# A change to a kernel

A Trainium2 kernel in raw Bass. Each change is traced through the code before it is run; then its result is given, and at the end why.

## The inputs

From the reference program:

~~~python
kernel_name = 'mk_prb_d2_jaxref_r8_f87a5e'
~~~

The reference program's inputs, by name, type and shape:

~~~text
L0_attn_token_embeddings: float32 [2, 1024, 128]
L0_attn_splat_positions: float32 [64, 128]
L0_attn_splat_log_scales: float32 [64]
L0_attn_splat_amplitudes: float32 [64]
L0_attn_Wv: float32 [128, 128]
L0_attn_Wo: float32 [128, 128]
L0_ffn_ln1_w: float32 [128]
L0_ffn_ln1_b: float32 [128]
L0_ffn_w_qkv: float32 [128, 384]
L0_ffn_w_proj: float32 [128, 128]
L0_ffn_ln2_w: float32 [128]
L0_ffn_ln2_b: float32 [128]
L0_ffn_gate_w: float32 [128, 8]
L0_ffn_gate_b: float32 [8]
L0_ffn_w1: float32 [8, 128, 512]
L0_ffn_w2: float32 [8, 512, 128]
L1_attn_Wq: float32 [128, 128]
L1_attn_Wk: float32 [128, 128]
L1_attn_Wv: float32 [128, 128]
L1_attn_Wkp: float32 [128, 128]
L1_attn_Wo: float32 [128, 128]
L1_attn_gamma: float32 [128]
L1_attn_beta: float32 [128]
L1_ffn_w_red: float32 [128, 16]
L1_ffn_wg: float32 [8, 16]
L1_ffn_w1: float32 [8, 128, 512]
L1_ffn_b1: float32 [8, 512]
L1_ffn_w2: float32 [8, 512, 128]
L1_ffn_b2: float32 [8, 128]
~~~

## The kernel

This version passes the check below. Parts that the changes do not touch are left out, as marked.

~~~python
from contextlib import ExitStack
import concourse.bass as bass
from concourse import mybir
F32 = mybir.dt.float32
BF16 = mybir.dt.bfloat16
I32 = mybir.dt.int32
ALU = mybir.AluOpType
ACT = mybir.ActivationFunctionType
X = mybir.AxisListType.X
P = 128
D = 128
B, T = 2, 1024
N = B * T
NT = N // P
CH = 512
NCH = N // CH
H, DK = 16, 8
S = 64
E = 8
HID = 512
FT = HID // P
LN_EPS = 1e-5
SPLAT_EPS = 1e-8
SCALE = float(DK) ** -0.5
HG = 4
NG = H // HG
GROUPS = B * NG
SPLITS = 3
KQ = SPLITS * SPLITS * DK
KX = KQ + SPLITS
RING = 3
MT = T // P
QH = T // CH
STEPS = QH * MT
UNITS = HG * MT
MTILES = NT + E
ER = 3
DI = D + 1
XR = 2 * ER
FIRST_TILE = {"m0": 0, "m1": MTILES}
LOOP_FROM = {"m0": 4, "m1": 10}
EW = HID + FT * D
EWB = EW + FT
W = 16
TB = 16
WIN = W + TB
NB = T // TB
PADT = T + W
ARENA = 27648
MOE0 = 8224
SC, MX, MXN, YB = 0, 4, 3, 7
AHEAD = 3
BIG = -1.0e30
PEEL, BODY, VRING = 2, 6, 6
WRING = 3
BLOCKS = B * NB
def chain(ins, steps):
    ins.then_inc(steps.sem, 1)
    steps.n += 1
    steps.eng.wait_ge(steps.sem, steps.base() + steps.n)
class Steps:
    def __init__(self, eng, sem):
        self.eng, self.sem, self.n, self.loop, self.per = eng, sem, 0, None, 0
    def base(self):
        return 0 if self.loop is None else self.loop * self.per
    def enter(self, i, per):
        self.loop, self.per, self.start = i, per, self.n
    def leave(self, times):
        assert self.n - self.start == self.per, (self.n - self.start, self.per)
        self.n += (times - 1) * self.per
        self.loop = None
def tile_loop(eng, step, tag):
    lo, hi = FIRST_TILE[tag] + LOOP_FROM[tag], FIRST_TILE[tag] + MTILES - 2
    assert (hi - lo) % XR == 0
    with eng.Fori(lo // XR, lo // XR + (hi - lo) // XR) as turn:
        for u in range(lo % XR, lo % XR + XR):
            step(turn, u)
def two_layers(nc, a, out):
    with ExitStack() as ctx:
        build(nc, ctx, a, out)
def build(nc, ctx, a, out):
    def sb(name, shape, dt=F32):
        return ctx.enter_context(nc.sbuf_tensor(name, shape, dt))
    def dram(name, shape, dt=F32):
        return nc.dram_tensor(name, shape, dt, kind="Internal").ap()
    sems = {}
    def sem(name):
        if name not in sems:
            sems[name] = ctx.enter_context(nc.semaphore(name))
        return sems[name]
    ps = ctx.enter_context(nc.psum_tensor("ps", [P, 8, CH], F32))
    x_tok = sb("x_tok", [P, NT, D])
    xn_tok = sb("xn_tok", [P, NT, D])
    moe_tok = sb("moe_tok", [P, NT, D])
    tmp_rows = sb("tmp_tok", [P, NT, DI])
    tmp_tok = tmp_rows[:, :, 0:D]
    xnT = sb("xnT", [P, N])
    hT = sb("hT", [P, N])
# ... lines 99 to 101 left out
    eps = sb("eps", [P, 1])
    rows = {}
    for name in ("L1_attn_gamma", "L1_attn_beta"):
        rows[name] = sb("row_" + name, [P, D])
    lncol = {}
    for name in ("L0_ffn_ln1_w", "L0_ffn_ln1_b", "L0_ffn_ln2_w", "L0_ffn_ln2_b"):
# ... lines 108 to 144 left out
    Yraw, at = carve(at, [P, NG, N])
    Vtok = tmp_tok
    Ytok1 = hT[:].rearrange("p (t d) -> p t d", d=D)
    mxh = sb("mx_halves", [P, UNITS, 2])
# ... lines 149 to 173 left out
    earlier = sb("earlier", [P, P], BF16)
# ... lines 175 to 226 left out
        def __init__(self, eng, tag, copy, affine=None):
            self.eng, self.tag, self.copy, self.affine = eng, tag, copy, affine
        def weights(self, turn, u):
            n = turn * XR + u
            if isinstance(n, int) and n == FIRST_TILE[self.tag]:
                self.eng.wait_ge(sem(f"{self.tag}_experts_ready"), 1)
                self.eng.wait_ge(sem(f"{self.tag}_weights"), 16 * (1 + E + (self.tag == "m1")))
            width = EWB if self.tag == "m1" else EW
            e = self.eng.value_load(tile_expert[0:1, bass.ds(n, 1)], min_val=0, max_val=E - 1)
            self.copy(wcur[:, u % ER, 0:width], wall[:, bass.ds(e, 1), 0:width].rearrange("p o w -> p (o w)")) \
                .then_inc(sem("tile_w_ready"), 1)
        def transposed(self, turn, u):
            self.eng.wait_ge(sem("tile_xsT_in_psum"), turn * XR + (u + 1))
            (self.affine or self.copy)(xsT[:, u % ER, :], ps[:, 0, 0:P]).then_inc(sem("tile_xsT_ready"), 1)
        def results(self, turn, u):
            n, s = turn * XR + u, u % ER
            self.eng.wait_ge(sem("tile_ys_in_psum"), turn * XR + (u + 1))
            if not (isinstance(n, int) and n < ER):
                self.eng.wait_ge(sem(f"tile_ys_stored{s}"), (turn * 2 + u // ER) * 16)
            self.copy(ys[:, s, :], ps[:, 4 + s, 0:D]).then_inc(sem("tile_ys_ready"), 1)
    block = ctx.enter_context(nc.Block())
    @block.sync
    def _(sp):
        def load(dst, src, s):
            sp.dma_start(dst, src).then_inc(sem(s), 16)
        load(x_tok[:], a["L0_attn_token_embeddings"].rearrange("b (n p) d -> p (b n) d", p=P), "x_in")
        for name, t in sqd.items():
            load(t[:], a[name], "w_in")
# ... lines 255 to 261 left out
        load(splat_amp[:], a["L0_attn_splat_amplitudes"].rearrange("(s o) -> s o", o=1), "splat_in")
        for name, t in rows.items():
            load(t[:], a[name].partition_broadcast(P), "rows_in")
        load(gate_b[:], a["L0_ffn_gate_b"].partition_broadcast(P), "rows_in")
        load(wproj[:], a["L0_ffn_w_proj"], "w_in")
        sp.wait_ge(sem("numbers_ready"), 1)
        for tag in FIRST_TILE:
            load(xs_d[tag].rearrange("(k p) d -> p k d", p=P), empty_rows, "slots_cleared")
        sp.wait_ge(sem("parts_ready"), NCH)
        load(qs_d.rearrange("s d t -> d s t"), parts[:, 0], "q_parts_stored")
        def load_q(G, slot):
            b, g = G // NG, G % NG
            for h in range(HG):
                for i in range(SPLITS):
                    v = qs_d[i, bass.ds((g * HG + h) * DK, DK), bass.ds(b * T, T)]
                    load(Qs[i * SPLITS * DK:(i + 1) * SPLITS * DK, slot, h * T:(h + 1) * T],
                         v.unsqueeze(0).broadcast_to([SPLITS, DK, T]), f"stack_in{slot}")
        def load_k(G, slot):
            b, g = G // NG, G % NG
            for h in range(HG):
                v = ks_d[bass.ds(g * HG + h, 1), :, bass.ds(b * T, T)]
                load(Ks[0:KQ, slot, h * T:(h + 1) * T], v.broadcast_to([SPLITS, SPLITS * DK, T]), f"stack_in{slot}")
        def store_max(G, slot):
            sp.wait_ge(sem("max_rows_ready"), G + 1)
            load(Qs[KQ:KX, slot, :], mxrow[:], f"maxrow_in{slot}")
# ... lines 287 to 298 left out
        def group(G, slot, prefetch=True):
            store_max(G + 1, (slot + 1) % RING)
            if prefetch:
                sp.wait_ge(sem("scores_done"), (G + 1) * STEPS * 2)
                load_q(G + RING, slot)
                load_k(G + RING, slot)
        for G in range(GROUPS - 1):
            group(G, G % RING, prefetch=G + RING < GROUPS)
        def expert_weights(tag, w1_d, w2_d, b1_d=None):
            load(wall[:, :, 0:HID], w1_d.rearrange("e d f -> d e f"), f"{tag}_weights")
            for e in range(E):
                load(wall[:, e, HID:EW].rearrange("p (f d) -> p f d", d=D),
                     w2_d[e].rearrange("(f p) d -> p f d", p=P), f"{tag}_weights")
            if b1_d is not None:
                load(wall[:, :, EW:EWB], b1_d.rearrange("p (e f) -> p e f", f=FT), f"{tag}_weights")
        def expert_tiles(tag, dst):
            n0 = FIRST_TILE[tag]
            def load_tile(turn, u):
                if not (isinstance(turn, int) and turn * XR + u < XR):
                    sp.wait_ge(sem(f"tile_ys_stored{u % ER}"), (turn * 2 + (u - XR) // ER + 1) * 16)
                load(xs[:, u % XR, :], xs_d[tag][bass.ds((turn * XR + u - n0) * P, P), :], f"tile_xs_in{u % XR}")
# ... lines 320 to 327 left out
            for c in range(NCH):
                v = slice(4 * c, 4 * c + 4)
                load(dst[:, v, :], ys_d[tag][0:N, :].rearrange("(n p) d -> p n d", p=P)[:, v, :], f"results_in{c}")
        sp.wait_ge(sem("scores_done"), GROUPS * STEPS * 2)
        expert_weights("m0", a["L0_ffn_w1"], a["L0_ffn_w2"])
        expert_tiles("m0", tmp_tok)
        for name, t in w1m.items():
            load(t[:], a[f"L1_{name}_T"], "w_l1")
# ... lines 336 to 341 left out
        for b in range(B):
            load(v_pad[b, 0:W, :], zero_rows[0:W, :], "v_stored")
            load(v_pad[b, W:PADT, :].rearrange("(n p) d -> p n d", p=P), tmp_tok[:, b * MT:(b + 1) * MT, :],
                 "v_stored")
        sp.wait_ge(sem("v_stored"), 64)
        def window(n, b, blk, slot):
            if not (isinstance(n, int) and n < VRING):
                sp.wait_ge(sem("vdiag_ready"), n - VRING + 1)
            src = v_pad[b, bass.ds(blk * TB, WIN), :]
            load(vwin[:, slot, :], src.unsqueeze(0).broadcast_to([HG, WIN, D]), f"window{slot}")
        for n in range(VRING):
            window(n, n % B, n // B, n)
# ... lines 354 to 360 left out
        for c in range(NCH):
            sp.wait_ge(sem("final"), c + 1)
            load(out.rearrange("b (n p) d -> p (b n) d", p=P)[:, 4 * c:4 * c + 4], x_tok[:, 4 * c:4 * c + 4], "stored")
        sp.wait_ge(sem("stored"), 16 * NCH)
    @block.gpsimd
    def _(pool):
        st = Steps(pool, sem("pool_chain"))
# ... lines 368 to 388 left out
        def scatter_ready(tag):
            pool.wait_ge(sem("slots_cleared"), 2 * 16)
            pool.wait_ge(sem(f"{tag}_slots_ready"), 1)
        def scatter(tag, src, t):
            pool.indirect_dma_start(
                out=xs_d[tag][:, :], out_offset=bass.IndirectOffsetOnAxis(ap=tok_slot[tag][:, t:t + 1], axis=0),
                in_=src[:, t, :], in_offset=None).then_inc(sem(f"{tag}_scattered"), 16)
        def send_results(tag):
            def send(turn, u):
                pool.wait_ge(sem("tile_ys_ready"), turn * XR + (u + 1))
                pool.indirect_dma_start(
                    out=ys_d[tag][:, :],
                    out_offset=bass.IndirectOffsetOnAxis(ap=xs[:, u % XR, D:DI].bitcast(I32), axis=0),
                    in_=ys[:, u % ER, :], in_offset=None).then_inc(sem(f"tile_ys_stored{u % ER}"), 16)
            for n in range(FIRST_TILE[tag], FIRST_TILE[tag] + MTILES):
                send(n // XR, n % XR)
        def values(G, slot):
            if not (isinstance(G, int) and G < RING):
                pool.wait_ge(sem("pv_done"), (G - RING + 1) * STEPS)
            b, g = G // NG, G % NG
            src = Vtok[:, bass.ds(b * MT, MT), bass.ds(g * HG * DK, HG * DK)]
            pool.tensor_copy(Vg[:, slot, :, :, 0:DK], src.rearrange("p m (h d) -> p m h d", d=DK)) \
                .then_inc(sem("vg_ready"), 1)
        pool.wait_ge(sem("v_tok_ready"), 1)
        for G in range(GROUPS):
            values(G, G % RING)
        def keep(m, pattern, base, mult, op=ALU.is_ge, fill=0.0):
            chain(pool.affine_select(out=m, in_=m, compare_op=op, fill=fill, base=base, pattern=pattern,
                                     channel_multiplier=mult), st)
# ... lines 418 to 447 left out
        def diagonals(n, b, blk, slot, turn):
            three = slot % WRING
            if not (isinstance(n, int) and n < WRING):
                pool.wait_ge(sem("win_scores"), n - 2)
            src = kpT[:, b, bass.ds(blk * TB, WIN)]
            pool.tensor_tensor(kdiag[:, three], src.unsqueeze(1).broadcast_to([P, H, WIN]),
                               head_rows[:].unsqueeze(2).broadcast_to([P, H, WIN]), ALU.mult) \
                .then_inc(sem("kdiag_ready"), 1)
# ... lines 456 to 468 left out
        SOLO = (NT + BODY - 1) // BODY
# ... lines 470 to 482 left out
    def _(act):
        def evacuate(dst, after, ready, affine=None):
            kw = {} if affine is None else {"scale": lncol[affine + "_w"][:], "bias": lncol[affine + "_b"][:]}
            for c in range(NCH):
                act.wait_ge(sem(after), c + 1)
                act.activation(dst[:, c * CH:(c + 1) * CH], ps[:, c, :], ACT.Identity if affine else ACT.Copy,
                               **kw).then_inc(sem(ready), 1)
        def std(n):
            act.wait_ge(sem("ln_var"), n)
            act.activation(col[:, 4, :], col[:, 3, :], ACT.Sqrt, bias=eps[:], scale=1.0 / D) \
                .then_inc(sem("ln_std"), 1)
# ... lines 494 to 507 left out
        def take_y(half):
            G = half // QH
            act.wait_ge(sem("pv_done"), (half + 1) * MT)
            b, g, col0 = G // NG, G % NG, (G // NG) * T + (half % QH) * CH
            act.activation(Yraw[:, g, col0:col0 + CH], ps[:, YB, :], ACT.Copy).then_inc(sem("y_taken"), 1)
# ... lines 513 to 557 left out
        def expert_gelu(tag, n, s, func, bias):
            act.wait_ge(sem("tile_h_in_psum"), n + 1)
            if bias:
                for f in range(FT):
                    last = act.activation(hid[:, s, f, :], ps[:, 1 + s, f * P:(f + 1) * P], func,
                                          bias=wcur[:, s, EW + f:EW + f + 1])
            else:
                last = act.activation(hid[:, s].rearrange("p f m -> p (f m)"), ps[:, 1 + s, :], func)
            last.then_inc(sem("tile_h_ready"), 1)
        def gelus(tag, func, copies=None):
            n0 = FIRST_TILE[tag]
            loop_from = n0 + LOOP_FROM[tag]
            def step(turn, u, copying=False):
                if copying:
                    copies.transposed(turn, u + 1)
                    copies.weights(turn, u + 1)
                expert_gelu(tag, turn * XR + u, u % ER, func, copies is not None)
                if copying and turn * XR + u > n0:
                    copies.results(turn, u - 1)
            if copies:
                copies.transposed(n0 // XR, 0)
                copies.weights(n0 // XR, 0)
            for n in range(n0, loop_from):
                step(n // XR, n % XR, copying=copies is not None)
            tile_loop(act, step, tag)
            for n in range(n0 + MTILES - 2, n0 + MTILES):
                step(n // XR, n % XR)
        gelus("m0", ACT.Gelu_apprx_tanh)
        std(4)
        act.wait_ge(sem("wg_norm2"), 1)
        act.activation(wgs[:, 1:2], wgs[:, 0:1], ACT.Sqrt).then_inc(sem("wg_norm"), 1)
        evacuate(xnT, "xn1T_in_psum", "xn1T_ready")
        for c in range(NCH):
            act.wait_ge(sem("red_in_psum"), c + 1)
            act.activation(redT[:, c * CH:(c + 1) * CH], ps[0:16, 4 + c, :], ACT.Copy).then_inc(sem("red_ready"), 1)
        for c in range(NCH):
            act.wait_ge(sem("v1_in_psum"), c + 1)
            act.activation(tmp_tok[:, 4 * c:4 * c + 4, :], ps[:, c, :].rearrange("p (n d) -> p n d", d=D),
                           ACT.Copy).then_inc(sem("v1_tok_ready"), 1)
        act.wait_ge(sem("gate1_shifted"), 1)
        act.activation(route[:, 3], route[:, 0], ACT.Exp).then_inc(sem("gate1_exp"), 1)
        for w, dst in enumerate((qT, kT, kpT, vT)):
            for c in range(NCH):
                act.wait_ge(sem("qkv1_in_psum"), w * NCH + c + 1)
                if w == 0:
                    v = dst[:, c * CH:(c + 1) * CH]
                else:
                    v = dst[:, c // QH, W + (c % QH) * CH:W + (c % QH + 1) * CH]
                act.activation(v, ps[:, 4 + (w * NCH + c) % 4, :], ACT.Copy) \
                    .then_inc(sem("qkv1_ready" if w else "q1_ready"), 1)
        act.wait_ge(sem("v_stored"), 64)
        act.activation(tmp_tok, xn_tok[:], ACT.Copy).then_inc(sem("xn1_rows_ready"), 1)
        def window_exp(n, two, three):
            act.wait_ge(sem("win_shifted"), n + 1)
            if not (isinstance(n, int) and n < 2):
                act.wait_ge(sem("win_rv"), n - 1)
            act.activation(wprobs[:, two].rearrange("p g s j -> p (g s j)"),
                           ps[:, 2 * three:2 * three + 2, :].rearrange("p a n -> p (a n)"), ACT.Exp, scale=SCALE) \
                .then_inc(sem("win_exp"), 1)
        for n in range(PEEL):
            window_exp(n, n % 2, n % 3)
        with act.Fori(0, (BLOCKS - PEEL) // BODY) as it:
            for u in range(BODY):
                window_exp(it * BODY + (PEEL + u), u % 2, (PEEL + u) % 3)
        gelus("m1", ACT.Gelu, TileCopies(act, "m1", lambda o, i: act.activation(o, i, ACT.Copy)))
        std(5)
    @block.tensor
    def _(pe):
        def transpose_all(src, after, done):
            for t in range(NT):
                if t % 4 == 0:
                    pe.wait_ge(sem(after), t // 4 + 1)
                m = pe.transpose(ps[:, t // 4, (t % 4) * P:(t % 4 + 1) * P], src[:, t, :], ident[:])
                if t % 4 == 3:
                    m.then_inc(sem(done), 1)
        pe.wait_ge(sem("ident_ready"), 2)
        pe.wait_ge(sem("ones_ready"), 1)
        pe.wait_ge(sem("consts_ready"), 1)
        pe.matmul(ps[:, 7, 0:1], earlier[:], ones_bf[:, 0:1], start=True, stop=True) \
            .then_inc(sem("number_in_psum"), 1)
        transpose_all(moe_tok, "h_ready", "hT_in_psum")
        pe.wait_ge(sem("w_in"), 5 * 16)
        def qk_products(w):
            for c in range(NCH):
                if w:
                    pe.wait_ge(sem("parts_ready"), c + 1)
                else:
                    pe.wait_ge(sem("hT_ready"), c + 1)
                pe.matmul(ps[:, c, :], wqkv[:, w * D:(w + 1) * D], hT[:, c * CH:(c + 1) * CH],
                          start=True, stop=True).then_inc(sem("qk_in_psum"), 1)
        qk_products(0)
        for t in range(NT):
            m = pe.matmul(ps[:, 4 + t // 4, (t % 4) * D:(t % 4 + 1) * D], hT[:, t * P:(t + 1) * P],
                          wqkv[:, 2 * D:3 * D], start=True, stop=True)
            if t % 4 == 3:
                m.then_inc(sem("v_in_psum"), 1)
        qk_products(1)
        def max_unit(G, slot, u):
            h, q = u // MT, u % MT
            for half in range(2):
                i = 2 * u + half
                n = G * (UNITS * 2) + i
                if i >= MXN:
                    pe.wait_ge(sem("max_taken"), n - MXN + 1)
                elif not (isinstance(G, int) and G == 0):
                    pe.wait_ge(sem("max_taken"), n if i == 0 else n - MXN)
                if i == 2 and not (isinstance(G, int) and G == 0):
                    pe.wait_ge(sem("max_rows_ready"), G)
                pe.matmul(ps[:, MX + i % MXN, :], Qs[0:KQ, slot, h * T + q * P:h * T + (q + 1) * P],
                          Ks[0:KQ, slot, h * T + half * CH:h * T + (half + 1) * CH], start=True, stop=True) \
                    .then_inc(sem("max_scores"), 1)
        def max_rows(G):
            pe.wait_ge(sem("max_split"), G + 1)
            pe.transpose(ps[0:SPLITS * UNITS, MX + 2, 0:P // 2].bitcast(BF16),
                         mxs[:].rearrange("p s u -> p (s u)"), ident_bf[:]).then_inc(sem("max_rows_in_psum"), 1)
        def await_stack(G, slot, turn):
            pe.wait_ge(sem(f"stack_in{slot}"), (turn + 1) * (16 * HG * (SPLITS + 1)))
        def group(G, slot, turn, more):
            def after(d):
                return (slot + d) % RING, turn + (slot + d) // RING
            pe.wait_ge(sem(f"maxrow_in{slot}"), (turn + 1) * 16)
            for k in range(STEPS + 1):
                n = G * STEPS + k
                half, m = k // MT, k % MT
                for pair in range(2):
                    if k < STEPS:
                        pe.wait_ge(sem("scores_taken"), n * 2 + pair + 1)
                        for h in (2 * pair, 2 * pair + 1):
                            mm = pe.matmul(ps[:, SC + h, :], Ks[0:KX, slot, h * T + m * P:h * T + (m + 1) * P],
                                           Qs[0:KX, slot, h * T + half * CH:h * T + (half + 1) * CH],
                                           start=True, stop=True)
                        mm.then_inc(sem("scores_done"), 1)
                        u = 2 * (k + AHEAD) + pair
                        if u < UNITS and more >= 1:
                            max_unit(G + 1, after(1)[0], u)
                        if u >= UNITS and more >= 2:
                            if u == UNITS:
                                await_stack(G + 2, *after(2))
                            max_unit(G + 2, after(2)[0], u - UNITS)
                if k == STEPS - AHEAD - 1 and more >= 1:
                    max_rows(G + 1)
                if k:
                    j = k - 1
                    pe.wait_ge(sem("scores_taken"), n * 2 + 2)
                    if j == 0:
                        pe.wait_ge(sem("vg_ready"), G + 1)
                    if j % MT == 0:
                        pe.wait_ge(sem("y_taken"), G * QH + (j // MT + 1))
                    for h in range(HG):
                        mm = pe.matmul(ps[32 * h:32 * h + 32, YB, :], Vg[:, slot, j % MT, h, :],
                                       probs[:, j % 2, h, :], start=j % MT == 0, stop=j % MT == MT - 1)
                    mm.then_inc(sem("pv_done"), 1)
        pe.wait_ge(sem("v_tok_ready"), 1)
        pe.wait_ge(sem("parts_ready"), 2 * NCH)
        await_stack(0, 0, 0)
        for u in range(UNITS):
            max_unit(0, 0, u)
        max_rows(0)
        await_stack(1, 1, 0)
        for u in range(2 * AHEAD):
            max_unit(1, 1, u)
        with pe.Fori(0, GROUPS // RING) as it:
            for slot in range(RING):
                group(it * RING + slot, slot, it, 2)
        for G in range(GROUPS // RING * RING, GROUPS):
            group(G, G % RING, G // RING, GROUPS - 1 - G)
        pe.wait_ge(sem("y_taken"), 1 + GROUPS * QH)
        pe.wait_ge(sem("scores_taken"), 2 + GROUPS * STEPS * 2)
        for t in range(NT):
            if t >= 4:
                pe.wait_ge(sem("quotients"), t - 3)
            for g in range(NG):
                m = pe.transpose(ps[:, t % 4, g * P:(g + 1) * P], Yraw[:, g, t * P:(t + 1) * P], ident[:])
            m.then_inc(sem("y_tok_in_psum"), 1)
        for t in range(NT):
            if t % 4 == 0:
                pe.wait_ge(sem("quotients"), t + 4)
            m = pe.transpose(ps[:, 4 + t // 4, (t % 4) * P:(t % 4 + 1) * P], tmp_tok[:, t, :], ident[:])
            if t % 4 == 3:
                m.then_inc(sem("yT_in_psum"), 1)
# ... lines 738 to 744 left out
        pe.wait_ge(sem("msa_done"), 1)
        transpose_all(tmp_tok, "h2_ready", "h2T_in_psum")
        pe.wait_ge(sem("h2T_ready"), NCH)
        for t in range(NT):
            m = pe.matmul(ps[:, 6, t * E:(t + 1) * E], hT[:, t * P:(t + 1) * P], gate_w[:], start=True, stop=True)
        m.then_inc(sem("gate_in_psum"), 1)
        def route_counts(tag, bank):
            pe.wait_ge(sem(f"{tag}_chosen"), 1)
            pe.matmul(ps[:, bank, 0:NT * E], earlier[:], chosen[:].rearrange("p t e -> p (t e)"),
                      start=True, stop=False, skip_group_check=True)
            for t in range(NT):
                m = pe.matmul(ps[:, bank, (t + 1) * E:(NT + 1) * E], ones_bf[:],
                              chosen[:, t, :].unsqueeze(1).broadcast_to([P, NT - t, E]),
                              start=False, stop=t == NT - 1, skip_group_check=True)
            m.then_inc(sem(f"{tag}_counts_in_psum"), 1)
        transpose_all(xn_tok, "xn_ready", "xnT_in_psum")
        pe.wait_ge(sem("splat_scale2"), 1)
        for c in range(NCH):
# ... lines 763 to 777 left out
            def turned(turn, u):
                n = turn * XR + u
                pe.wait_ge(sem(f"tile_xs_in{u % XR}"), (turn + (u // XR + 1)) * 16)
                if not (isinstance(n, int) and n == 0):
                    pe.wait_ge(sem("tile_xsT_ready"), n)
                pe.transpose(ps[:, 0, 0:P], xs[:, u % XR, 0:D], ident[:]).then_inc(sem("tile_xsT_in_psum"), 1)
            def hidden(turn, u):
                pe.wait_ge(sem("tile_xsT_ready"), turn * XR + (u + 1))
                pe.wait_ge(sem("tile_w_ready"), turn * XR + (u + 1))
                for f in range(FT):
                    m = pe.matmul(ps[:, 1 + u % ER, f * P:(f + 1) * P], wcur[:, u % ER, f * P:(f + 1) * P],
                                  xsT[:, u % ER, :], start=True, stop=True)
                m.then_inc(sem("tile_h_in_psum"), 1)
# ... lines 791 to 803 left out
            def step(turn, u, first=False, last=False):
                if not last:
                    turned(turn, u + 1)
                hidden(turn, u)
                if not first:
                    results(turn, u - 1)
# ... lines 810 to 821 left out
        for b in range(B):
            pe.wait_ge(sem("gauss_ready"), b + 1)
            for t in range(MT):
                n = b * MT + t
                m = pe.matmul(ps[:, b, 0:S], xn_tok[:, n, :], gauss[:, n, :], start=t == 0, stop=t == MT - 1)
            m.then_inc(sem("xg_in_psum"), 1)
        for b in range(B):
# ... lines 829 to 840 left out
        pe.wait_ge(sem("splat_taken"), 1)
        transpose_all(xn_tok, "xn1_ready", "xn1T_in_psum")
        pe.wait_ge(sem("w_l1"), 8 * 16)
        for c in range(NCH):
# ... lines 845 to 878 left out
        TB_, RL = 6, 7
# ... lines 880 to 886 left out
            if first:
                m = mask_toks[:].rearrange("p s j -> p (s j)")
                pe.matmul(ps[:, bank, :], mask_keys[:].rearrange("p j c -> p (j c)"),
                          m.unsqueeze(1).broadcast_to([P, 2, TB * W]), start=True, stop=False,
                          skip_group_check=True)
            for g in (2 * half, 2 * half + 1):
                mm = pe.matmul(ps[:, bank, (g % 2) * TB * W:(g % 2 + 1) * TB * W],
                               kdiag[:, three, HG * g:HG * g + HG, :].rearrange("p j c -> p (j c)"),
                               qk[:, three].rearrange("p s j -> p (s j)"),
                               start=g % 2 == 0 and not first, stop=False, skip_group_check=True)
            if half:
                mm.then_inc(sem("win_scores"), 1)
        def turn_max(n, two):
            pe.wait_ge(sem("win_cmax"), n + 1)
            if not (isinstance(n, int) and n == 0):
                pe.wait_ge(sem("win_mparts"), n)
            pe.matmul(ps[:, TB_, 0:P], ident_bf[:], mask_seen[:], start=True, stop=False, skip_group_check=True)
            for part in range(2):
                mm = pe.matmul(ps[64 * part:64 * part + 64, TB_, 0:P], cmax[:, two], ident[:],
                               start=False, stop=True, skip_group_check=True)
            mm.then_inc(sem("win_max_in_psum"), 1)
        def shift(n, three):
            pe.wait_ge(sem("win_mparts"), n + 1)
            lhs = mparts[:].rearrange("p j c -> p (j c)")
            for g in range(NG):
                mm = pe.matmul(ps[:, 2 * three + g // 2, (g % 2) * TB * W:(g % 2 + 1) * TB * W], lhs,
                               spread[:, g].rearrange("p s j -> p (s j)"),
                               start=False, stop=g % 2 == 1, skip_group_check=True)
            mm.then_inc(sem("win_shifted"), 1)
        def value_products(n, two, three):
            pe.wait_ge(sem("win_exp"), n + 1)
            pe.wait_ge(sem("vdiag_ready"), n + 1)
            if not (isinstance(n, int) and n == 0):
                pe.wait_ge(sem("win_den_taken"), n)
            for part in range(2):
                for g in range(NG):
                    lhs = vdiag[:, three, g] if part == 0 else quad_rows[:]
                    mm = pe.matmul(ps[32 * g:32 * g + 32, RL, part * TB * W:(part + 1) * TB * W],
                                   lhs.rearrange("p j d -> p (j d)"),
                                   wprobs[:, two, g].rearrange("p s j -> p (s j)"), start=True, stop=True,
                                   skip_group_check=True)
            mm.then_inc(sem("win_rv"), 1)
        for n in range(PEEL):
            scores(n, n % 2, n, 0, True)
            if n:
                turn_max(n - 1, (n - 1) % 2)
            scores(n, n % 2, n, 1, True)
            if n:
                shift(n - 1, n - 1)
        with pe.Fori(0, (BLOCKS - PEEL) // BODY) as it:
            for u in range(BODY):
                n = it * BODY + (PEEL + u)
                scores(n, u % 2, (PEEL + u) % 3, 0, False)
                turn_max(it * BODY + (PEEL + u - 1), (u - 1) % 2)
                scores(n, u % 2, (PEEL + u) % 3, 1, False)
                value_products(it * BODY + (PEEL + u - 2), u % 2, (PEEL + u - 2) % 3)
                shift(it * BODY + (PEEL + u - 1), (PEEL + u - 1) % 3)
        turn_max(BLOCKS - 1, (BLOCKS - 1) % 2)
        shift(BLOCKS - 1, (BLOCKS - 1) % 3)
        value_products(BLOCKS - 2, 0, (BLOCKS - 2) % 3)
        value_products(BLOCKS - 1, 1, (BLOCKS - 1) % 3)
        def project(n):
            c = n - (LOOP_FROM["m1"] - NCH)
            if c == 0:
                pe.wait_ge(sem("zT_ready"), 1)
            if c > 0:
                pe.wait_ge(sem("wo_taken"), c)
            if c >= 0:
                for t in range(4 * c, 4 * c + 4):
                    m = pe.matmul(ps[:, 7, (t % 4) * D:(t % 4 + 1) * D], zT[:, t * P:(t + 1) * P], w1m["Wo"][:],
                                  start=True, stop=True)
                m.then_inc(sem("wo_in_psum"), 1)
        expert_tiles("m1", between=project)
    @block.vector
    def _(dve):
        st = Steps(dve, sem("dve_chain"))
        def bc(v, n):
            return v.unsqueeze(2).broadcast_to([P, NT, n])
        def row(v):
            return v.unsqueeze(1).broadcast_to([P, NT, D])
        def layernorm(dst, src, n, done, chunk=None):
            for t in range(NT):
                if chunk and t % 4 == 0:
                    chunk(t // 4)
                last = dve.bn_stats(stats[:, t, :], src[:, t, :])
            chain(last, st)
            mean0, m2_0, mean1, m2_1 = (stats[:, :, i] for i in (1, 2, 4, 5))
            dve.tensor_tensor(col[:, 0, :], mean0, mean1, ALU.add)
            dve.tensor_tensor(col[:, 1, :], mean0, mean1, ALU.subtract)
            chain(dve.tensor_tensor(col[:, 2, :], m2_0, m2_1, ALU.add), st)
            dve.tensor_scalar(col[:, 0, :], col[:, 0, :], -0.5, None, ALU.mult)
            chain(dve.tensor_tensor(col[:, 1, :], col[:, 1, :], col[:, 1, :], ALU.mult), st)
            dve.scalar_tensor_tensor(col[:, 3, :], col[:, 1, :], D / 4.0, col[:, 2, :], ALU.mult, ALU.add) \
                .then_inc(sem("ln_var"), 1)
            dve.wait_ge(sem("ln_std"), n)
            chain(dve.reciprocal(col[:, 3, :], col[:, 4, :]), st)
            for t in range(NT):
                last = dve.tensor_scalar(dst[:, t, :], src[:, t, :], col[:, 0, t:t + 1], col[:, 3, t:t + 1],
                                         ALU.add, ALU.mult)
                if t % 4 == 3:
                    last.then_inc(sem(done), 1)
            dve.wait_ge(sem(done), NCH)
        dve.wait_ge(sem("consts_ready"), 1)
        dve.wait_ge(sem("number_in_psum"), 1)
        chain(dve.tensor_scalar(te_f[:], count[:], float(P), ps[:, 7, 0:1], ALU.mult, ALU.add), st)
        chain(dve.tensor_scalar(empty_rows[:, :, D:DI].rearrange("p k o -> p (k o)").bitcast(I32), te_f[:], float(N), None, ALU.add), st)
        dve.tensor_scalar(tmp_rows[:, :, D:DI].rearrange("p t o -> p (t o)").bitcast(I32), tile_start[:],
                          ps[:, 7, 0:1], None, ALU.add).then_inc(sem("numbers_ready"), 1)
        dve.wait_ge(sem("x_in"), 16)
        layernorm(xn_tok, x_tok, 1, "xn_ready")
        layernorm(moe_tok, xn_tok, 2, "h_ready")
        for w in range(2):
            for c in range(NCH):
                n = w * NCH + c
                r1 = part_rest[:, n % 2, :]
                dve.wait_ge(sem("part_hi"), n + 1)
                dve.tensor_tensor(r1, ps[:, n % 4, :], parts[:, w, 0, c * CH:(c + 1) * CH], ALU.subtract) \
                    .then_inc(sem("part_r1"), 1)
                dve.wait_ge(sem("part_mid"), n + 1)
                dve.tensor_tensor(parts[:, w, 2, c * CH:(c + 1) * CH], r1, parts[:, w, 1, c * CH:(c + 1) * CH],
                                  ALU.subtract).then_inc(sem("parts_ready"), 1)
        dve.wait_ge(sem("splat_in"), 64)
        chain(dve.tensor_tensor(splat_sq[:], splat[:], splat[:], ALU.mult), st)
        chain(dve.tensor_reduce(scol[:, 4:5], splat_sq[:], X, ALU.add), st)
        chain(dve.tensor_scalar(splatT[:], splatT[:], -2.0, None, ALU.mult), st)
        dve.wait_ge(sem("splat_scale"), 1)
        chain(dve.tensor_tensor(scol[:, 1:2], scol[:, 0:1], scol[:, 0:1], ALU.mult), st)
        chain(dve.reciprocal(scol[:, 2:3], scol[:, 1:2]), st)
        dve.tensor_scalar(scol[:, 3:4], scol[:, 2:3], -0.5, None, ALU.mult).then_inc(sem("splat_scale2"), 1)
        dve.wait_ge(sem("splat_scale2"), 1)
        def max_unit(G, u):
            for i in (2 * u, 2 * u + 1):
                dve.wait_ge(sem("max_scores"), G * (UNITS * 2) + (i + 1))
                dve.tensor_reduce(mxh[:, u, i % 2:i % 2 + 1], ps[:, MX + i % MXN, :], X, ALU.max) \
                    .then_inc(sem("max_taken"), 1)
        def max_rows(G, before=None):
            dve.wait_ge(sem("max_taken"), (G + 1) * (UNITS * 2))
            chain(dve.tensor_reduce(nmx[:], mxh[:], X, ALU.max, negate=True), st)
            chain(dve.tensor_copy(mxs[:, 0, :], nmx[:]), st)
            chain(dve.tensor_tensor(mxr[:], nmx[:], mxs[:, 0, :], ALU.subtract), st)
            chain(dve.tensor_copy(mxs[:, 1, :], mxr[:]), st)
            dve.tensor_tensor(mxs[:, 2, :], mxr[:], mxs[:, 1, :], ALU.subtract).then_inc(sem("max_split"), 1)
            dve.wait_ge(sem("max_rows_in_psum"), G + 1)
            if before is not None:
                slot, turn = before
                dve.wait_ge(sem(f"maxrow_in{slot}"), (turn + 1) * 16)
            dve.tensor_copy(mxrow[:], ps[0:SPLITS * UNITS, MX + 2, 0:P // 2].bitcast(BF16)) \
                .then_inc(sem("max_rows_ready"), 1)
        def group_maxima(G, slot, turn, more):
            for u in range(2 * AHEAD, UNITS):
                max_unit(G + 1, u)
            max_rows(G + 1, (slot, turn))
            if more >= 2:
                for u in range(2 * AHEAD):
                    max_unit(G + 2, u)
        for u in range(UNITS):
            max_unit(0, u)
        max_rows(0)
        for u in range(2 * AHEAD):
            max_unit(1, u)
        with dve.Fori(0, GROUPS // RING) as it:
            st.enter(it, 4 * RING)
            for slot in range(RING):
                group_maxima(it * RING + slot, slot, it, 2)
        st.leave(GROUPS // RING)
        for G in range(GROUPS // RING * RING, GROUPS - 1):
            group_maxima(G, G % RING, G // RING, GROUPS - 1 - G)
        for t in range(NT):
            dve.wait_ge(sem("y_tok_in_psum"), t + 1)
            v = ps[:, t % 4, :].rearrange("p (h r) -> p h r", r=32)
            chain(dve.reciprocal(rden[:, t % 2], v[:, :, DK:DK + 1]), st)
            dve.tensor_tensor(tmp_tok[:, t, :].rearrange("p (h d) -> p h d", d=DK), v[:, :, 0:DK],
                              rden[:, t % 2].broadcast_to([P, H, DK]), ALU.mult).then_inc(sem("quotients"), 1)
        for c in range(NCH):
            dve.wait_ge(sem("proj_in_psum"), c + 1)
            last = dve.tensor_tensor(moe_tok[:, 4 * c:4 * c + 4, :],
                                     ps[:, c, :].rearrange("p (t d) -> p t d", d=D),
                                     xn_tok[:, 4 * c:4 * c + 4, :], ALU.add)
        last.then_inc(sem("msa_done"), 1)
        dve.wait_ge(sem("msa_done"), 1)
        layernorm(tmp_tok, moe_tok, 3, "h2_ready")
        def ebc(v):
            return v.unsqueeze(2).broadcast_to([P, NT, E])
        def first_max(logits, dst, done):
            chain(dve.tensor_reduce(col[:, 4, :], logits, X, ALU.max), st)
            chain(dve.tensor_tensor(route[:, 1], logits, ebc(col[:, 4, :]), ALU.is_equal), st)
            for e in range(E):
                last = dve.memset(route[:, 2, :, e:e + 1], float(E - e))
            chain(last, st)
            chain(dve.tensor_tensor(route[:, 1], route[:, 1], route[:, 2], ALU.mult), st)
            chain(dve.tensor_reduce(col[:, 5, :], route[:, 1], X, ALU.max), st)
            dve.tensor_tensor(dst, route[:, 1], ebc(col[:, 5, :]), ALU.is_equal).then_inc(sem(done), 1)
            dve.wait_ge(sem(done), 1)
        def route_slots(tag):
            dve.wait_ge(sem(f"{tag}_counts_in_psum"), 1)
# ... lines 1082 to 1109 left out
        route_slots("m0")
        chain(dve.tensor_tensor(x_tok[:], x_tok[:], moe_tok[:], ALU.add), st)
        def tile_copies(copies, n0, start, tag):
            def step(turn, u, first=False, last=False):
                if not last:
                    copies.transposed(turn, u + 1)
                    copies.weights(turn, u + 1)
                if not first:
                    copies.results(turn, u - 1)
            if start == 0:
                copies.transposed(n0 // XR, 0)
                copies.weights(n0 // XR, 0)
            for n in range(n0 + start, n0 + LOOP_FROM[tag]):
                step(n // XR, n % XR, first=n == n0)
            tile_loop(dve, step, tag)
            for n in range(n0 + MTILES - 2, n0 + MTILES):
                step(n // XR, n % XR, last=n == n0 + MTILES - 1)
            copies.results((n0 + MTILES - 1) // XR, XR - 1)
        def times_one(o, i):
            return dve.tensor_scalar(o, i, 1.0, None, ALU.mult)
        def ln2_affine(o, i):
            return dve.tensor_scalar(o, i, lncol["L0_ffn_ln2_w"][:], lncol["L0_ffn_ln2_b"][:], ALU.mult, ALU.add)
# ... lines 1132 to 1146 left out
        NL = NT // 3 * 3
# ... lines 1148 to 1152 left out
                          col[:, 5, 0:NL].rearrange("p (c t o) -> p c t o", t=3, o=1)
                          .broadcast_to([P, NL // 3, 3, D]), ALU.mult)
        dve.tensor_scalar(splat_out[:, NL, :], ps[:, NT // 3, 0:D], col[:, 5, NL:NT], None, ALU.mult) \
            .then_inc(sem("splat_taken"), 1)
        dve.wait_ge(sem("splat_taken"), 1)
        chain(dve.tensor_tensor(x_tok[:], x_tok[:], splat_out[:], ALU.add), st)
        def gathered0(c):
            v = slice(4 * c, 4 * c + 4)
            dve.wait_ge(sem(f"results_in{c}"), 16)
            chain(dve.tensor_tensor(x_tok[:, v, :], x_tok[:, v, :], tmp_tok[:, v, :], ALU.add), st)
        dve.wait_ge(sem("w_l1"), 8 * 16)
        chain(dve.tensor_tensor(wgn[:], wg[:], wg[:], ALU.mult), st)
        dve.tensor_reduce(wgs[:, 0:1], wgn[:], X, ALU.add).then_inc(sem("wg_norm2"), 1)
        layernorm(xn_tok, x_tok, 4, "xn1_ready", chunk=gathered0)
        dve.wait_ge(sem("wg_norm"), 1)
        chain(dve.tensor_scalar(wgs[:, 2:3], wgs[:, 1:2], 1e-4, None, ALU.max), st)
        chain(dve.reciprocal(wgs[:, 3:4], wgs[:, 2:3]), st)
        dve.tensor_scalar(wgn[:], wg[:], wgs[:, 3:4], None, ALU.mult).then_inc(sem("wgn_ready"), 1)
        dve.wait_ge(sem("wgT_in_psum"), 1)
        dve.tensor_copy(wgT[:], ps[0:16, 5, 0:E]).then_inc(sem("wgT_ready"), 1)
        dve.wait_ge(sem("gate1_in_psum"), 1)
        lg = ps[:, 4, 0:NT * E].rearrange("p (t e) -> p t e", e=E)
        chain(dve.tensor_reduce(col[:, 4, :], lg, X, ALU.max), st)
        dve.tensor_tensor(route[:, 0], lg, ebc(col[:, 4, :]), ALU.subtract).then_inc(sem("gate1_shifted"), 1)
        dve.wait_ge(sem("gate1_exp"), 1)
        chain(dve.tensor_reduce(col[:, 6, :], route[:, 3], X, ALU.add), st)
        chain(dve.reciprocal(col[:, 7, :], col[:, 6, :]), st)
        chain(dve.tensor_tensor(route[:, 3], route[:, 3], ebc(col[:, 7, :]), ALU.mult), st)
        first_max(route[:, 3], chosen[:], "m1_chosen")
        chain(dve.tensor_reduce(score[:], route[:, 3], X, ALU.max), st)
        route_slots("m1")
        dve.wait_ge(sem("mask_in_psum"), 1)
        dve.tensor_copy(mask_seen[:], ps[:, 0, 0:P])
        dve.tensor_copy(mask_once[0:64], ps[0:64, 0, 0:P]).then_inc(sem("mask_taken"), 1)
        def key_max(n, two, three):
            dve.wait_ge(sem("win_scores"), n + 1)
            if not (isinstance(n, int) and n < 2):
                dve.wait_ge(sem("win_max_in_psum"), n - 1)
            dve.tensor_reduce(cmax[:, two].rearrange("p (g s) -> p g s", s=TB),
                              ps[:, 2 * three:2 * three + 2, :].rearrange("p a (g s j) -> p (a g) s j", s=TB, j=W),
                              X, ALU.max).then_inc(sem("win_cmax"), 1)
        def max_parts(n, per=None):
            dve.wait_ge(sem("win_max_in_psum"), n + 1)
            if not (isinstance(n, int) and n == 0):
                dve.wait_ge(sem("win_shifted"), n)
            chain(dve.tensor_reduce(nM[:], ps[:, 6, 0:P].rearrange("p (j c) -> p j c", c=WIN), X, ALU.max,
                                    negate=True), st)
            wide = nM[:].unsqueeze(2).broadcast_to([P, HG, WIN])
            chain(dve.tensor_tensor(mparts[:], mask_once[:].rearrange("p (j c) -> p j c", c=WIN), wide, ALU.add), st)
            dve.tensor_tensor(mparts[64:P], wide[64:P], mparts[64:P], ALU.subtract) \
                .then_inc(sem("win_mparts"), 1)
        def first_key_sum(n, b, blk, two):
            dve.wait_ge(sem("win_rv"), n + 1)
            vw = vT[:, b, bass.ds(blk * TB + 1, TB + W - 1)]
            vw = bass.AP(vw.tensor, vw.offset, [list(vw.ap[0]), [1, TB], [1, W]])
            r = ps[:, 7, 0:TB * W].rearrange("p (s j) -> p s j", j=W)
            den = ps[:, 7, TB * W:2 * TB * W].rearrange("p (s j) -> p s j", j=W)
            chain(dve.tensor_tensor(rv[:, two], r, vw, ALU.mult), st)
            dve.tensor_reduce(denT[:, bass.ds(blk * TB + b * T, TB)], den, X, ALU.add) \
                .then_inc(sem("win_den_taken"), 1)
            dve.tensor_reduce(zT[:, bass.ds(blk * TB + b * T, TB)], rv[:, two], X, ALU.add) \
                .then_inc(sem("win_z"), 1)
        for n in range(PEEL):
            if n:
                max_parts(n - 1)
            key_max(n, n % 2, n % 3)
        with dve.Fori(0, (BLOCKS - PEEL) // BODY) as it:
            st.enter(it, 3 * BODY)
            for u in range(BODY):
                max_parts(it * BODY + (PEEL + u - 1))
                key_max(it * BODY + (PEEL + u), u % 2, (PEEL + u) % 3)
                first_key_sum(it * BODY + (PEEL + u - 2), u % B, it * (BODY // B) + (PEEL + u - 2) // B, u % 2)
        st.leave((BLOCKS - PEEL) // BODY)
        max_parts(BLOCKS - 1)
        first_key_sum(BLOCKS - 2, 0, NB - 1, 0)
        first_key_sum(BLOCKS - 1, 1, NB - 1, 1)
        dve.wait_ge(sem("win_z"), BLOCKS)
        dve.wait_ge(sem("win_den_taken"), BLOCKS)
        chain(dve.reciprocal(denT[:], denT[:]), st)
        dve.tensor_tensor(zT[:], zT[:], denT[:], ALU.mult).then_inc(sem("zT_ready"), 1)
        dve.wait_ge(sem("m1_scattered"), 16 * NT)
        for c in range(NCH):
            v = slice(4 * c, 4 * c + 4)
            dve.wait_ge(sem("wo_in_psum"), c + 1)
            dve.tensor_tensor(tmp_tok[:, v, :], ps[:, 7, :].rearrange("p (t d) -> p t d", d=D), xn_tok[:, v, :],
                              ALU.add).then_inc(sem("wo_taken"), 1)
        n = FIRST_TILE["m1"] + LOOP_FROM["m1"]
        dve.wait_ge(sem("tile_xsT_ready"), n + 1)
        dve.wait_ge(sem("tile_w_ready"), n + 1)
        dve.wait_ge(sem("tile_ys_ready"), n - 1)
        tile_copies(TileCopies(dve, "m1", times_one), FIRST_TILE["m1"], LOOP_FROM["m1"], "m1")
        dve.wait_ge(sem("wo_taken"), NCH)
        layernorm(xn_tok, tmp_tok, 5, "attn1_done")
        chain(dve.tensor_tensor(xn_tok[:], xn_tok[:], row(rows["L1_attn_gamma"][:]), ALU.mult), st)
        chain(dve.tensor_tensor(xn_tok[:], xn_tok[:], row(rows["L1_attn_beta"][:]), ALU.add), st)
        chain(dve.tensor_tensor(x_tok[:], x_tok[:], xn_tok[:], ALU.add), st)
        for c in range(NCH):
            dve.wait_ge(sem(f"results_in{c}"), 2 * 16)
            for t in range(4 * c, 4 * c + 4):
                last = dve.scalar_tensor_tensor(x_tok[:, t, :], Ytok1[:, t, :], score[:, t:t + 1], x_tok[:, t, :],
                                                ALU.mult, ALU.add)
            last.then_inc(sem("final"), 1)
_INS = ["L0_attn_token_embeddings", "L0_attn_splat_positions", "L0_attn_splat_log_scales",
        "L0_attn_splat_amplitudes", "L0_attn_Wv", "L0_attn_Wo", "L0_ffn_ln1_w", "L0_ffn_ln1_b",
        "L0_ffn_w_qkv", "L0_ffn_w_proj", "L0_ffn_ln2_w", "L0_ffn_ln2_b", "L0_ffn_gate_w", "L0_ffn_gate_b",
        "L0_ffn_w1", "L0_ffn_w2", "L1_attn_gamma", "L1_attn_beta", "L1_ffn_w_red", "L1_ffn_wg",
        "L1_ffn_w1", "L1_ffn_w2", "L1_ffn_b2"]
def laid_out(inputs):
    import numpy as np
    got = {name: np.ascontiguousarray(inputs[name]) for name in _INS}
    got["splat_positions_T"] = np.ascontiguousarray(np.asarray(inputs["L0_attn_splat_positions"]).T)
    for name in ("Wq", "Wk", "Wv", "Wkp", "Wo"):
        got[f"L1_{name}_T"] = np.ascontiguousarray(np.asarray(inputs[f"L1_attn_{name}"]).T)
    b1 = np.asarray(inputs["L1_ffn_b1"]).reshape(E, FT, P)
    got["L1_b1_cols"] = np.ascontiguousarray(b1.transpose(2, 0, 1).reshape(P, E * FT))
    return got
def kernel(**inputs):
    import concourse.bacc as bacc
    from concourse.bass_utils import run_bass_kernel_spmd
    nc = bacc.Bacc("TRN2", target_bir_lowering=False, num_devices=1)
    arrays, aps = {}, {}
    for name, v in laid_out(inputs).items():
        arrays[f"in_{name}"] = v
        aps[name] = nc.dram_tensor(f"in_{name}", v.shape, mybir.dt.from_np(v.dtype), kind="ExternalInput").ap()
    out = nc.dram_tensor("out_x", (B, T, D), F32, kind="ExternalOutput").ap()
    two_layers(nc, aps, out)
    r = run_bass_kernel_spmd(nc, [arrays], core_ids=[0])
    return r.results[0]["out_x"]
~~~

## The check

Each version is built for the chip and then run in the instruction-level simulator with its race detector on. The run must end, and the outputs must be finite and agree with the reference within bounds. A version can fail by a data race, a semaphore race, a deadlock, NaN or inf, wrong values, a read of memory that it has not written, or a refusal by the build. The simulator fills memory that was never written with NaN and refuses most reads of bytes that still belong to an earlier tile.

## Change 1, to the kernel above

~~~diff
--- before.py
+++ after.py
@@ -646,6 +646,7 @@
                 pe.matmul(ps[:, c, :], wqkv[:, w * D:(w + 1) * D], hT[:, c * CH:(c + 1) * CH],
                           start=True, stop=True).then_inc(sem("qk_in_psum"), 1)
         qk_products(0)
+        pe.wait_ge(sem("numbers_ready"), 1)
         for t in range(NT):
             m = pe.matmul(ps[:, 4 + t // 4, (t % 4) * D:(t % 4 + 1) * D], hT[:, t * P:(t + 1) * P],
                           wqkv[:, 2 * D:3 * D], start=True, stop=True)
@@ -964,7 +965,7 @@
             return v.unsqueeze(2).broadcast_to([P, NT, n])
         def row(v):
             return v.unsqueeze(1).broadcast_to([P, NT, D])
-        def layernorm(dst, src, n, done, chunk=None):
+        def ln_stats(src, chunk=None):
             for t in range(NT):
                 if chunk and t % 4 == 0:
                     chunk(t // 4)
@@ -978,6 +979,7 @@
             chain(dve.tensor_tensor(col[:, 1, :], col[:, 1, :], col[:, 1, :], ALU.mult), st)
             dve.scalar_tensor_tensor(col[:, 3, :], col[:, 1, :], D / 4.0, col[:, 2, :], ALU.mult, ALU.add) \
                 .then_inc(sem("ln_var"), 1)
+        def ln_apply(dst, src, n, done):
             dve.wait_ge(sem("ln_std"), n)
             chain(dve.reciprocal(col[:, 3, :], col[:, 4, :]), st)
             for t in range(NT):
@@ -986,15 +988,18 @@
                 if t % 4 == 3:
                     last.then_inc(sem(done), 1)
             dve.wait_ge(sem(done), NCH)
+        def layernorm(dst, src, n, done, chunk=None):
+            ln_stats(src, chunk)
+            ln_apply(dst, src, n, done)
+        dve.wait_ge(sem("x_in"), 16)
+        layernorm(xn_tok, x_tok, 1, "xn_ready")
+        layernorm(moe_tok, xn_tok, 2, "h_ready")
         dve.wait_ge(sem("consts_ready"), 1)
         dve.wait_ge(sem("number_in_psum"), 1)
         chain(dve.tensor_scalar(te_f[:], count[:], float(P), ps[:, 7, 0:1], ALU.mult, ALU.add), st)
         chain(dve.tensor_scalar(empty_rows[:, :, D:DI].rearrange("p k o -> p (k o)").bitcast(I32), te_f[:], float(N), None, ALU.add), st)
         dve.tensor_scalar(tmp_rows[:, :, D:DI].rearrange("p t o -> p (t o)").bitcast(I32), tile_start[:],
                           ps[:, 7, 0:1], None, ALU.add).then_inc(sem("numbers_ready"), 1)
-        dve.wait_ge(sem("x_in"), 16)
-        layernorm(xn_tok, x_tok, 1, "xn_ready")
-        layernorm(moe_tok, xn_tok, 2, "h_ready")
         for w in range(2):
             for c in range(NCH):
                 n = w * NCH + c
@@ -1230,21 +1235,22 @@
         dve.wait_ge(sem("win_den_taken"), BLOCKS)
         chain(dve.reciprocal(denT[:], denT[:]), st)
         dve.tensor_tensor(zT[:], zT[:], denT[:], ALU.mult).then_inc(sem("zT_ready"), 1)
+        chain(dve.tensor_tensor(x_tok[:], x_tok[:], row(rows["L1_attn_beta"][:]), ALU.add), st)
         dve.wait_ge(sem("m1_scattered"), 16 * NT)
-        for c in range(NCH):
+        def projected(c):
             v = slice(4 * c, 4 * c + 4)
             dve.wait_ge(sem("wo_in_psum"), c + 1)
             dve.tensor_tensor(tmp_tok[:, v, :], ps[:, 7, :].rearrange("p (t d) -> p t d", d=D), xn_tok[:, v, :],
                               ALU.add).then_inc(sem("wo_taken"), 1)
+            dve.wait_ge(sem("wo_taken"), c + 1)
+        ln_stats(tmp_tok, chunk=projected)
         n = FIRST_TILE["m1"] + LOOP_FROM["m1"]
         dve.wait_ge(sem("tile_xsT_ready"), n + 1)
         dve.wait_ge(sem("tile_w_ready"), n + 1)
         dve.wait_ge(sem("tile_ys_ready"), n - 1)
         tile_copies(TileCopies(dve, "m1", times_one), FIRST_TILE["m1"], LOOP_FROM["m1"], "m1")
-        dve.wait_ge(sem("wo_taken"), NCH)
-        layernorm(xn_tok, tmp_tok, 5, "attn1_done")
+        ln_apply(xn_tok, tmp_tok, 5, "attn1_done")
         chain(dve.tensor_tensor(xn_tok[:], xn_tok[:], row(rows["L1_attn_gamma"][:]), ALU.mult), st)
-        chain(dve.tensor_tensor(xn_tok[:], xn_tok[:], row(rows["L1_attn_beta"][:]), ALU.add), st)
         chain(dve.tensor_tensor(x_tok[:], x_tok[:], xn_tok[:], ALU.add), st)
         for c in range(NCH):
             dve.wait_ge(sem(f"results_in{c}"), 2 * 16)
~~~

### Trace

**Step 1. Hunks in order.**
- PE: `pe.wait_ge(sem("numbers_ready"), 1)` is added between `qk_products(0)` (banks 0 to 3) and the V products (banks 4 to 7).
- DVE: `layernorm` is cut in two. `ln_stats(src, chunk)` ends at the `ln_var` increment, and `ln_apply(dst, src, n, done)` starts at the `ln_std` wait. They touch `stats`, `col[:, 0..4]`, `ln_var`, `ln_std` and `dve_chain`.
- DVE: a `layernorm` wrapper is added. The `x_in` wait and layernorms 1 and 2 move above the `consts_ready` and `number_in_psum` waits and the three number instructions (`te_f`, `empty_rows`, `tmp_rows` column D, `ps[:, 7, 0:1]`).
- DVE tail: `x_tok += beta` is added just after `zT_ready`. The four `wo_in_psum` chunks become `projected(c)`, called from `ln_stats(tmp_tok, chunk=projected)`, each with a wait on `wo_taken`. The later `wo_taken` NCH wait and the old beta addition are removed. `ln_apply(..., 5, ...)` stays after `tile_copies`.

**Step 2. Does the moved read of bank 7 still see the number?** PE writes it with `pe.matmul(ps[:, 7, 0:1], earlier[:], ones_bf[:, 0:1], ...)`, incrementing `number_in_psum`. DVE now reads it after `h_ready` has reached 4. In that interval PE runs `transpose_all(moe_tok, ...)`, where `t // 4` is 0, 1, 2, 3, so banks 0 to 3; then `qk_products(0)`, banks 0 to 3. The V products start at bank 4 and reach bank 7 at t=12. Without a wait, t=12 could overwrite column 0 or collide with the DVE read. The added wait stands before t=0, and `numbers_ready` is incremented by the third number instruction, the last reader of the bank. The other reader, the `te_f` instruction, is waited for by its `chain` before that. Bank 7 is closed by the added PE wait.

**Step 3. Can the new PE wait close a cycle?** PE reaches it after `hT_ready` values 1 to 4, which come from the transposes, which need `h_ready`. DVE increments `h_ready` in layernorm 2, before the numbers, and the numbers need `consts_ready` and `number_in_psum`, the latter issued by PE before its transposes. ACT's `std(1)` and `std(2)` answer `ln_var`, which does not depend on numbers by any printed line. The `part_hi` waits of DVE come after the numbers and need `qk_in_psum`, four of which precede the PE wait. SP waits for `numbers_ready` after issuing the `x_in` load, so the load does not depend on it. No cycle is found.

**Step 4. SP and the cleared slots.** `sp.wait_ge(sem("numbers_ready"), 1)` precedes the two loads of `empty_rows`; they only start later. Pool's `scatter_ready` waits for `slots_cleared` at 32. SP's later `parts_ready` wait is at 4, and the four increments come from DVE after the numbers. The order holds.

**Step 5. Do layernorms 1 and 2 destroy anything the numbers need?** Their targets are `xn_tok`, `moe_tok`, `stats` and `col`; the numbers read `count`, `tile_start`, `te_f` and PSUM. `tmp_rows[:, :, D:DI]` is a column beside `tmp_tok = tmp_rows[:, :, 0:D]`, so V rows copied into the first 128 columns do not touch it. The placement of `empty_rows`, `count` and `tile_start` stands in left-out lines. `empty_rows` was already read by a DMA that nothing printed ordered against the layernorms, so an overlap with their targets is not suggested by any printed line.

**Step 6. What else did the early `consts_ready` wait order?** Layernorm 1 on DVE reads only `x_tok` and its own buffers. But ACT's `std` reads `bias=eps[:]` after waiting only for `ln_var` in its printed body. Before the change, DVE's `consts_ready` wait lay ahead of the first `ln_var`, so it could have carried an order to ACT. Who writes `eps`, and whether ACT waits for that writer before `std(1)`, is in left-out lines (368 to 388, 494 to 507). The printed lines show no fault here, and the point stays as a residual risk.

**Step 7. The beta row.** `row(rows["L1_attn_beta"][:])` comes from a DMA on `rows_in`. The read moved up; is a `rows_in` wait lost between the places? Every DVE line from `zT_ready` to the old use is printed, and none waits for `rows_in`. Any `rows_in` wait of DVE's own that ordered the old read therefore precedes the new one too. It is an SBUF operand of a legal `tensor_tensor`.

**Step 8. Does anyone read `x_tok` between?** After `layernorm(xn_tok, x_tok, 4, ...)`, whose input chunks were chained, printed readers are the final additions and SP's store after `final`. The sum x + beta + gamma·n + expert differs from the old one in rounding order only. The new instruction is chained, so the later `x_tok` addition sees it. `xn_tok` is not changed by it.

**Step 9. The projected chunks.** t=0: `projected(0)` waits for `wo_in_psum` 1, writes rows 0 to 3 of `tmp_tok`, increments `wo_taken` to 1 and waits for 1; then `bn_stats` reads rows 0 to 3. The Trainium skill's Vector page says a same-engine read after a write needs a semaphore; the added wait supplies it. t=4 does the same with 2, and t=12 with 4. The overwriting of `tmp_tok` still follows `m1_scattered` at 16·16 = 256.

PE's `project` has c=0 at n=6, waiting for `zT_ready`, which DVE increments earlier. At c=1 it waits for `wo_taken` 1, given before the bn_stats of chunk 0. At c=3 it waits for 3. No wait by DVE within `ln_stats` needs ACT, so it advances; bank 7 is rewritten only after each take.

**Step 10. Do the statistics survive `tile_copies`?** After `ln_stats`, `col[:, 0]` holds minus the mean and `col[:, 3]` the variance sum. `tile_copies` touches `tile_expert`, `wall`, `wcur`, `xsT`, `ys` and PSUM, with no `col`, no `stats`, no `tmp_tok`. ACT's `std(5)` follows `gelus("m1", ...)`, waits for `ln_var` 5 and writes `col[:, 4]`. The fifth increment now comes early, yet `std(4)` waits for 4, met by the fourth layernorm much before. `ln_apply` waits for `ln_std` 5 and then takes the reciprocal. The tmp_tok rows it reads are intact: SP's m1 results go to `Ytok1`, a view of `hT`.

**Step 11. Handoff and counters.** ACT handles m1 copies through the first ten tiles; DVE still takes over after the unchanged `tile_xsT_ready`, `tile_w_ready` and `tile_ys_ready` waits. More DVE work before them only delays. `chain` counts in trace order; the moved chains lie outside both `st.enter`/`st.leave` regions (12 and 18 per trip), so the assertion holds. The removed `wo_taken` NCH wait is covered by the wait for 4 inside `projected(3)`.

**Step 12. Weighing.** No printed line leads to a fault. The riskiest new access is the late DVE read of `ps[:, 7, 0:1]` against V products, closed by `pe.wait_ge(sem("numbers_ready"), 1)`. The one open place is the order of `eps` for ACT, where a missing wait would be a race. The forecast is that the version passes.

Verdict before the run: it passes the check (chance of passing: 77 in 100).

### Result

The version passed the check.

## Why change 1 passed

A near version failed with a data race:

~~~text
PsumBankConflict: PSUM bank conflict (core 0): PE WRITE(ps) and the earlier DVE READ(ps) both use PSUM bank 7, partitions 0-31, and nothing orders them: the earlier instruction is DVE instruction #81 and engine PE is only synchronized with DVE instructions through #78.
[cut]
~~~

From that version to this one:

~~~diff
--- before.py
+++ after.py
@@ -647,4 +647,5 @@
                           start=True, stop=True).then_inc(sem("qk_in_psum"), 1)
         qk_products(0)
+        pe.wait_ge(sem("numbers_ready"), 1)
         for t in range(NT):
             m = pe.matmul(ps[:, 4 + t // 4, (t % 4) * D:(t % 4 + 1) * D], hT[:, t * P:(t + 1) * P],
@@ -1237,11 +1238,11 @@
         chain(dve.tensor_tensor(x_tok[:], x_tok[:], row(rows["L1_attn_beta"][:]), ALU.add), st)
         dve.wait_ge(sem("m1_scattered"), 16 * NT)
-        for c in range(NCH):
+        def projected(c):
             v = slice(4 * c, 4 * c + 4)
             dve.wait_ge(sem("wo_in_psum"), c + 1)
             dve.tensor_tensor(tmp_tok[:, v, :], ps[:, 7, :].rearrange("p (t d) -> p t d", d=D), xn_tok[:, v, :],
                               ALU.add).then_inc(sem("wo_taken"), 1)
-        dve.wait_ge(sem("wo_taken"), NCH)
-        ln_stats(tmp_tok)
+            dve.wait_ge(sem("wo_taken"), c + 1)
+        ln_stats(tmp_tok, chunk=projected)
         n = FIRST_TILE["m1"] + LOOP_FROM["m1"]
         dve.wait_ge(sem("tile_xsT_ready"), n + 1)
~~~

The weak place is the late read of the number. `pe.matmul(ps[:, 7, 0:1], earlier[:], ones_bf[:, 0:1], ...)` puts it in bank 7, and the V products write bank 7 at t=12 to 15 (`4 + t // 4`).

In the kernel before the change, the DVE reads stood ahead of both layernorms. PE's waits on `h_ready` therefore ordered them before any V product. The change moves the reads behind the layernorms, so `h_ready` no longer covers them. The added `pe.wait_ge(sem("numbers_ready"), 1)` does: its increment sits on the third number instruction, the last reader, and `chain` already covers the `te_f` reader.

The near version lacks that wait. Its other difference, the unfused `wo_in_psum` loop, stands in the DVE tail, far later than instruction #81, so it is not what the message names. The message says PE is synchronized through DVE #78 and conflicts with #81. One layernorm is 16+6+1+16 = 39 DVE instructions and two are 78, if waits are not counted. So #78 carries the last `h_ready` increment, and #79 to #81 are the three number instructions. The reader #81 is the `tmp_rows` instruction, and the next PE writes to bank 7 after the number's matmul are the V products.

The deciding rule, that two engines must not use one PSUM bank in the same 32-partition quadrant unordered, is in the message and the Trainium skill's PSUM page. That page adds that the hardware does not arbitrate such a collision; the effect here was not run on a chip.

The trace in hindsight. The forecast was right. Step 2 decided it: V products reach bank 7 at t=12, and the added PE wait closes the read. The near version's message confirms that hazard.

Step 9 is false in "No wait by DVE within `ln_stats` needs ACT". DVE waits on `wo_in_psum`, PE gives it between expert tiles, and PE's `hidden` waits on `tile_xsT_ready` and `tile_w_ready`, which ACT supplies for the first eleven m1 tiles. The conclusion stands, because the printed ACT copy steps wait for nothing later on DVE.

Steps 3 and 6 rested partly on left-out ACT lines, step 5 on left-out placement, and steps 9 and 10 on the left-out `expert_tiles` body. The pass settles, for the simulator, the doubts about `eps`, buffer overlap and a cycle.

To carry over. When a PSUM read is moved later on one engine, find the next access, read or write, to that bank by another engine and check that its wait covers the last reader, not merely an earlier instruction of the reading engine.
